# Transformer layer: multi-head attention, layer norm, quantised gated feed-forward, layer norm

A Trainium2 kernel in raw Bass, and a series of changes to it. Each change is traced through the code, then its result is given.

Five engine programs run side by side and are ordered only by explicit semaphores. Queries and keys are split into three bf16 parts and stacked by DMA into `stack[b]`, where nine row slots form the products and three more rows subtract the row maxima found by a first pass of score matmuls. Over 64 steps the tensor engine makes scores, scalar exponentiates them, and the value product accumulates in PSUM, while a three-bank ring carries the first pass, transposes and output projection. After a layer norm, 56 tiles compute the gate and up products in banks 4 to 7. The down product accumulates in banks 0 to 3, six tiles behind, and a second layer norm closes each block.

## The inputs

The reference program's inputs, by name, type and shape:

~~~text
L0_attn_x: float32 [2, 1024, 512]
L0_attn_Wqk_w: float32 [128, 512]
L0_attn_Wqk_b: float32 [128]
L0_attn_Wv_w: float32 [64, 512]
L0_attn_Wv_b: float32 [64]
L0_attn_Wo_w: float32 [512, 64]
L0_attn_Wo_b: float32 [512]
L0_ffn_gate_q: int32 [1792, 512]
L0_ffn_gate_s: float32 [1792, 4]
L0_ffn_up_q: int32 [1792, 512]
L0_ffn_up_s: float32 [1792, 4]
L0_ffn_down_q: int32 [512, 1792]
L0_ffn_down_s: float32 [512, 14]
~~~

## The kernel

This version passes the check below.

~~~python
from contextlib import ExitStack
import numpy as np
import concourse.bass as bass
from concourse import mybir
ALU = mybir.AluOpType
ACT = mybir.ActivationFunctionType
F32 = mybir.dt.float32
F16 = mybir.dt.float16
BF16 = mybir.dt.bfloat16
I32 = mybir.dt.int32
AX = mybir.AxisListType
P = 128
B, N, D = 2, 1024, 512
T = B * N
H, E = 8, 8
HD = H * E
I = 1792
C = D // P
G = I // P
TB = 512
NB = T // TB
BT = TB // P
KT = N // P
SLOTS = 12
KR = SLOTS * E
MROW = 9 * E
VC = 32
HG = 4
NG = H // HG
STEPS = NG * KT
ALL = NB * STEPS
FG = HG * BT * 2
FIRST = NB * NG * FG
AHEAD = FG + 14
TILES = NB * G
LAG = 6
NM = LAG + 2
EPS = 1e-5
WSCALE = 1024.0
MINUS_ONES = float(np.array([0xBF80BF80], np.uint32).view(np.float32)[0])
def build(nc, x, xT, wqkT, bqk, wvT, bv, woT, gq, gs, uq, us, dq, ds, out):
    ctx = ExitStack()
    with ctx:
        def sb(name, shape, dt):
            return ctx.enter_context(nc.sbuf_tensor(name, shape, dt))
        def sem(name):
            return ctx.enter_context(nc.semaphore(name))
        stack = [sb(f"stack{b}", [P, 2, H * N], BF16) for b in range(B)]
        ks = [stack[b][0:KR, 0, :].rearrange("p (h n) -> p h n", h=H) for b in range(B)]
        qs = [stack[b][0:KR, 1, :].rearrange("p (k h n) -> p k h n", k=N // TB, h=H) for b in range(B)]
        wd = stack[0][:, :, 0:G * D].bitcast(F16).rearrange("p s (g n) -> p s g n", g=G)
        mparts = stack[1][:, 0, 0:2 * NM * TB].bitcast(F16).rearrange("p (s k n) -> p s k n", s=2, k=NM)
        yt = stack[1][:, 1, 0:2 * BT * TB].bitcast(F32).rearrange("p (t n) -> p t n", t=BT)
        arena = sb("arena", [P, NB, C * TB], F32)
        xt = [arena[:, k, :].rearrange("p (c n) -> p c n", c=C) for k in range(2)]
        vst = [arena[:, 2 + b, :].rearrange("p (k h v) -> p k h v", k=KT, h=H) for b in range(B)]
        x1t = [arena[:, k, :].bitcast(F16).rearrange("p (s c n) -> p s c n", s=2, c=C) for k in range(NB)]
        x1 = sb("x1", [P, T // P, D], F32)
        qkf = x1[:, 8:10, :].rearrange("p a n -> p (a n)")
        res1 = x1[:, 10:12, :].rearrange("p a n -> p (a n)")
        part = [x1[:, 12 + i, :].bitcast(BF16) for i in range(3)]
        vtmp = x1[:, 15, :]
        wg = sb("wg", [P, C, I], F16)
        wu = sb("wu", [P, C, I], F16)
        pbuf = sb("pbuf", [P, 4, 2 * TB], F32)
        tmp = pbuf[:, :, :].rearrange("p a (b n) -> p (a b) n", b=2)
        ag, au, sg = [tmp[:, 0 + k, :] for k in range(2)], [tmp[:, 2 + k, :] for k in range(2)], \
            [tmp[:, 4 + k, :] for k in range(2)]
        dqs = sb("dqs", [P, 2, D], F16)
        dsb = sb("dsb", [P, 2, D], F32)
        bg, bu = [tmp[:, 6, :], dsb[:, 0, :]], [tmp[:, 7, :], dsb[:, 1, :]]
        w32 = sb("w32", [P, D], F32)
        sdr = sb("sdr", [G, D], F32)
        x32 = sb("x32", [P, C, D], F32)
        wqk_s = sb("wqk_s", [P, C, 2 * HD], F32)
        wv_s = sb("wv_s", [P, C, HD], F32)
        wo_s = sb("wo_s", [KR, D], F32)
        bqk_s = sb("bqk_s", [P, 1], F32)
        bv_s = sb("bv_s", [P, 1], F32)
        gs_s = sb("gs_s", [P, G, C], F32)
        us_s = sb("us_s", [P, G, C], F32)
        ident = sb("ident", [P, P], F32)
        mhalf = sb("mhalf", [P, BT], F32)
        warm = sb("warm", [P, 1], F32)
        avt = sb("avt", [P, 2, TB], F32)
        att = sb("att", [P, BT, KR], F32)
        attT = sb("attT", [KR, TB], F32)
        rec = sb("rec", [P, BT, HG], F32)
        mxh = sb("mxh", [P, 2, HG * BT, 2], F32)
        mx = sb("mx", [P, 2, HG * BT], F32)
        mres = sb("mres", [HG * BT, 2, P], F32)
        mp = sb("mp", [HG * BT, 2, 3, P], BF16)
        st = sb("st", [P, BT, 6], F32)
        mv = sb("mv", [P, BT, 2], F32)
        veps = sb("veps", [P, BT], F32)
        rstd = sb("rstd", [P, BT], F32)
        ps = ctx.enter_context(nc.psum_tensor("ps", [P, 8, TB], F32))
        bank = [ps[:, k, :] for k in range(8)]
        AVB, GUB = 6, 4
        RING, TAIL_RING = (4, 5, 7), (0, 1, 2)
        ds_scaled = nc.dram_tensor("ds_scaled", [G, D], F32, kind="Internal").ap()
        s_xt = [[sem(f"xt_loaded{k}_{c}") for c in range(C)] for k in range(2)]
        s_wqk = sem("qk_weights_loaded")
        s_bqk = sem("qk_bias_loaded")
        s_wv = sem("v_weights_loaded")
        s_wo = sem("out_weights_loaded")
        s_x = [sem(f"x_loaded{b}") for b in range(B)]
        s_gu = sem("gate_up_loaded")
        s_sc = sem("gate_up_scales_loaded")
        s_sdr = sem("down_scales_loaded")
        s_sds = sem("down_scales_multiplied")
        s_sdd = sem("down_scales_stored")
        s_dq = [sem(f"down_q_loaded{k}") for k in range(2)]
        s_dsb = [sem(f"down_scales_spread{k}") for k in range(2)]
        s_id = sem("identity_ready")
        s_fill = sem("stack_rows_filled")
        s_zero = sem("v_zeroed")
        s_const = sem("constants_set")
        s_proj = sem("projection_full")
        s_projr = sem("projection_read")
        s_vt = sem("v_transposed")
        s_vc = sem("v_placed")
        s_split = sem("qk_residual_ready")
        s_parts = sem("qk_parts_ready")
        s_stk = [sem(f"k_and_q_block0_stacked{b}") for b in range(B)]
        s_stp = sem("rest_of_k_stacked0")
        s_stq = [sem(f"q_block1_stacked{b}") for b in range(B)]
        s_rf = sem("ring_full")
        s_rr = {"dve": sem("ring_read_by_dve"), "act": sem("ring_read_by_act")}
        s_mxc = sem("maxima_combined")
        s_msp = sem("maxima_split")
        s_mrow = sem("max_parts_ready")
        s_mld = [sem(f"max_rows_in_stack{g}") for g in range(NG)]
        s_scf = sem("scores_full")
        s_exp = sem("exp_done")
        s_av = sem("av_step_done")
        s_ave = sem("av_evacuated")
        s_rec = sem("denominators_inverted")
        s_bn = sem("ln_stats_of_tile")
        s_st = sem("ln_mean_variance_ready")
        s_ve = sem("ln_variance_plus_eps")
        s_rstd = sem("ln_inverse_ready")
        s_x1 = sem("x1_ready")
        s_hi = sem("x1t_high_ready")
        s_lo = sem("x1t_low_ready")
        s_w32 = sem("down_weights_dequantised")
        s_wh = sem("down_weights_high_ready")
        s_wl = sem("down_weights_low_ready")
        s_guf = sem("gate_up_full")
        s_a0 = sem("even_group_scaled")
        s_gud = sem("odd_group_added")
        s_gsum = sem("gate_summed")
        s_usum = sem("up_summed")
        s_silu = sem("silu_done")
        s_mul = sem("inner_ready")
        s_mh = sem("inner_high_ready")
        s_ml = sem("inner_low_ready")
        s_dn = sem("down_tile_done")
        s_dnl = sem("down_last_bank_done")
        s_ye = sem("down_evacuated")
        s_y = sem("down_added")
        s_res = sem("result_ready")
        s_out = sem("output_stored")
        block = ctx.enter_context(nc.Block())
        def ring_at(n):
            first = [("first", AHEAD + 4 * n + j, 0) for j in range(4) if AHEAD + 4 * n + j < FIRST]
            other = []
            f, r = divmod(n + 3, KT)
            if r == 0 and f < NB * NG:
                other.append(("M", f, 0))
            f, r = divmod(n - 9, KT)
            if r == 0 and 0 <= f:
                other.append(("avT", f, 0))
            u, r = divmod(n - STEPS, STEPS)
            if 0 <= u < NB - 1:
                if r == 2:
                    other.append(("attT", u, 0))
                if r in WO_AT:
                    other.append(("wo", u, WO_AT.index(r)))
                if r in X1T_AT:
                    other.append(("x1T", u, X1T_AT.index(r)))
            return first[0:2] + other + first[2:4]
        WO_AT, X1T_AT = (4, 6, 7, 8), (12, 13, 14, 15)
        before = [("first", n, 0) for n in range(AHEAD)]
        before.insert(FG + 5, ("M", 0, 0))
        tail = [("avT", NB * NG - 1, 0), ("attT", NB - 1, 0)] + [("wo", NB - 1, k) for k in range(BT)] \
            + [None, None, None] + [("x1T", NB - 1, c) for c in range(C)]
        def tail_at(t, half):
            i = 2 * t + half
            return [tail[i]] if i < len(tail) and tail[i] else []
        ring_order = before + [use for n in range(ALL) for use in ring_at(n)]
        BEFORE_TAIL = len(ring_order)
        ring_order = ring_order + [use for use in tail if use]
        ring_index = {use: i for i, use in enumerate(ring_order)}
        def ring_bank(*use):
            i = ring_index[use]
            return bank[RING[i % 3] if i < BEFORE_TAIL else TAIL_RING[i % 3]]
        def ring_count(*use):
            return ring_index[use] + 1
        def reader(use):
            return "act" if use[0] in ("attT", "x1T") else "dve"
        read_counts = []
        for i, use in enumerate(ring_order):
            read_counts.append(1 + sum(reader(other) == reader(use) for other in ring_order[:i]))
        def wait_read(engine, *use):
            engine.wait_ge(s_rr[reader(use)], read_counts[ring_index[use]])
        def wait_ring_read(engine, end):
            for name in ("dve", "act"):
                engine.wait_ge(s_rr[name], sum(reader(use) == name for use in ring_order[:end]))
        def k_slot(engine, b, i, j, done):
            r = (3 * i + j) * E
            engine.dma_start(ks[b][r:r + E, :, :], part[j][HD:2 * HD, :]).then_inc(done, 16)
        def q_slot(engine, b, i, j, block):
            r = (3 * i + j) * E
            engine.dma_start(qs[b][r:r + E, block, :, :], part[i][0:HD, block * TB:(block + 1) * TB])\
                  .then_inc((s_stk, s_stq)[block][b], 16)
        @block.sync
        def _(sp):
            def load_xt(b):
                for k in range(2):
                    if b == 0 and k == 0:
                        sp.dma_start(wqk_s[:], wqkT).then_inc(s_wqk, 16)
                    for c in range(C):
                        q0 = (2 * b + k) * TB
                        sp.dma_start(xt[k][:, c, :], xT[c, :, q0:q0 + TB]).then_inc(s_xt[k][c], 16)
                    if b == 0 and k == 0:
                        sp.dma_start(bqk_s[:], bqk).then_inc(s_bqk, 16)
            load_xt(0)
            sp.dma_start(wv_s[:], wvT).then_inc(s_wv, 16)
            sp.dma_start(bv_s[:], bv).then_inc(s_wv, 16)
            sp.wait_ge(s_fill, 2)
            for i in range(3):
                sp.wait_ge(s_parts, i + 1)
                for j in range(3):
                    q_slot(sp, 0, i, j, 0)
            for j in range(3):
                sp.wait_ge(s_parts, 3 + j + 1)
                k_slot(sp, 0, 0, j, s_stk[0])
            sp.wait_ge(s_proj, 3)
            load_xt(1)
            for i in range(3):
                for j in range(3):
                    q_slot(sp, 0, i, j, 1)
            sp.dma_start(wo_s[:], woT).then_inc(s_wo, 16)
            def max_rows(f):
                u, g = divmod(f, NG)
                sp.wait_ge(s_mrow, f + 1)
                sp.wait_ge(s_rf, ring_count("first", (f + 1) * FG - 1, 0))
                b, k = divmod(u, N // TB)
                for i in range(3):
                    dst = qs[b][MROW + i:MROW + i + 1, k, g * HG:(g + 1) * HG, :]
                    sp.dma_start(dst, mp[:, f % 2, i, :]).then_inc(s_mld[g], 16)
            max_rows(0)
            sp.dma_start(gs_s[:], gs).then_inc(s_sc, 16)
            sp.dma_start(us_s[:], us).then_inc(s_sc, 16)
            sp.dma_start(sdr[:], ds).then_inc(s_sdr, 16)
            max_rows(1)
            sp.dma_start(x1[:, 0:8, :], x[0:8].rearrange("t p n -> p t n")).then_inc(s_x[0], 16)
            max_rows(2)
            max_rows(3)
            sp.wait_ge(s_stk[1], 16 * 18)
            sp.wait_ge(s_stq[1], 16 * 9)
            sp.wait_ge(s_vt, B)
            sp.dma_start(x1[:, 8:16, :], x[8:16].rearrange("t p n -> p t n")).then_inc(s_x[1], 16)
            for f in range(4, NB * NG):
                max_rows(f)
            for blk in range(NB - 1):
                sp.wait_ge(s_res, BT * (blk + 1))
                sp.dma_start(out[blk * BT:(blk + 1) * BT].rearrange("t p n -> p t n"),
                             x1[:, blk * BT:(blk + 1) * BT, :]).then_inc(s_out, 16)
            for t in range(T // P - BT, T // P):
                sp.wait_ge(s_res, t + 1)
                sp.dma_start(out[t], x1[:, t, :]).then_inc(s_out, 16)
            sp.wait_ge(s_out, 16 * (NB - 1 + BT))
        @block.gpsimd
        def _(pool):
            nc.gpsimd.memset(ident[:], 0.0).then_inc(s_id, 1)
            pool.wait_ge(s_id, 1)
            nc.gpsimd.affine_select(out=ident[:], in_=ident[:], compare_op=ALU.not_equal, fill=1.0, base=0,
                                    pattern=[[-1, P]], channel_multiplier=1).then_inc(s_id, 1)
            pool.wait_ge(s_id, 2)
            def fill(b):
                for k, value in enumerate((MINUS_ONES, 0.0)):
                    if 2 * b + k:
                        pool.wait_ge(s_fill, 2 * b + k)
                    nc.gpsimd.memset(stack[b][64:96, k, :].bitcast(F32), value).then_inc(s_fill, 1)
            fill(0)
            def inverse(n, tiles=slice(0, BT)):
                pool.wait_ge(s_st, n + 1)
                nc.gpsimd.tensor_scalar(veps[:, tiles], mv[:, tiles, 1], EPS, None, ALU.add).then_inc(s_ve, 1)
                pool.wait_ge(s_ve, n + 1)
                nc.gpsimd.tensor_tensor(rstd[:, tiles], veps[:, tiles], mhalf[:, tiles], ALU.pow).then_inc(s_rstd, 1)
            def load_down(g):
                if g >= 2:
                    pool.wait_ge(s_w32, g - 1)
                pool.dma_start(dqs[:, g % 2, :], dq[g]).then_inc(s_dq[g % 2], 16)
                pool.dma_start(dsb[:, g % 2, :], ds_scaled[g:g + 1, :].to_broadcast([P, D])).then_inc(s_dsb[g % 2], 16)
            def down_weights(g):
                if g + 1 < G:
                    load_down(g + 1)
                pool.wait_ge(s_dq[g % 2], 16 * (g // 2 + 1))
                pool.wait_ge(s_dsb[g % 2], 16 * (g // 2 + 1))
                if g:
                    pool.wait_ge(s_wl, g)
                else:
                    pool.wait_ge(s_fill, 4)
                nc.gpsimd.tensor_tensor(w32[:], dqs[:, g % 2, :], dsb[:, g % 2, :], ALU.mult).then_inc(s_w32, 1)
                if g == 0:
                    pool.wait_ge(s_scf, 2 * ALL // B)
                pool.wait_ge(s_w32, g + 1)
                nc.gpsimd.tensor_copy(wd[:, 0, g, :], w32[:]).then_inc(s_wh, 1)
                pool.wait_ge(s_wh, g + 1)
                nc.gpsimd.tensor_tensor(wd[:, 1, g, :], w32[:], wd[:, 0, g, :], ALU.subtract).then_inc(s_wl, 1)
                pool.wait_ge(s_wl, g + 1)
            for j in range(3):
                pool.wait_ge(s_parts, 3 + j + 1)
                for i in (1, 2):
                    k_slot(pool, 0, i, j, s_stp)
            pool.wait_ge(s_stk[0], 16 * 12)
            pool.wait_ge(s_stp, 16 * 6)
            for c in range(C):
                pool.dma_start(wg[:, c, :], gq[c]).then_inc(s_gu, 16)
                pool.dma_start(wu[:, c, :], uq[c]).then_inc(s_gu, 16)
            fill(1)
            pool.wait_ge(s_fill, 4)
            pool.wait_ge(s_projr, 5)
            pool.wait_ge(s_stq[0], 16 * 9)
            nc.gpsimd.tensor_copy(part[0], qkf).then_inc(s_parts, 1)
            pool.wait_ge(s_parts, 7)
            nc.gpsimd.tensor_tensor(res1, qkf, part[0], ALU.subtract).then_inc(s_split, 1)
            pool.wait_ge(s_split, 3)
            nc.gpsimd.tensor_copy(part[1], res1).then_inc(s_parts, 1)
            pool.wait_ge(s_parts, 8)
            nc.gpsimd.tensor_tensor(part[2], res1, part[1], ALU.subtract).then_inc(s_parts, 1)
            pool.wait_ge(s_parts, 9)
            for i in range(3):
                for j in range(3):
                    k_slot(pool, 1, i, j, s_stk[1])
                    q_slot(pool, 1, i, j, 0)
            for i in range(3):
                for j in range(3):
                    q_slot(pool, 1, i, j, 1)
            pool.wait_ge(s_sds, 1)
            pool.dma_start(ds_scaled, sdr[:]).then_inc(s_sdd, 16)
            pool.wait_ge(s_sdd, 16)
            def x1_low(u, c):
                pool.wait_ge(s_hi, u * C + c + 1)
                wait_read(pool, "x1T", u, c)
                nc.gpsimd.tensor_tensor(x1t[u][:, 1, c, :], x32[:, c, :], x1t[u][:, 0, c, :], ALU.subtract)\
                  .then_inc(s_lo, 1)
            inverse(0)
            load_down(0)
            for c in range(C):
                x1_low(0, c)
            for g in range(G):
                down_weights(g)
                if g == 3:
                    inverse(1)
                if g in (5, 6):
                    x1_low(1, 2 * (g - 5))
                    x1_low(1, 2 * (g - 5) + 1)
                if g == 10:
                    inverse(2)
            for c in range(C):
                x1_low(2, c)
            def inner_low(t):
                pool.wait_ge(s_mh, t + 1)
                if t:
                    pool.wait_ge(s_ml, t)
                if t >= NM:
                    pool.wait_ge(s_dn, t - NM + 1)
                nc.gpsimd.tensor_tensor(mparts[:, 1, t % NM, :], sg[t % 2], mparts[:, 0, t % NM, :],
                                        ALU.subtract).then_inc(s_ml, 1)
            def sums(t):
                for acc, half, summed, done in ((ag, bg, s_gsum, 3), (au, bu, s_usum, 4)):
                    pool.wait_ge(s_gud, 4 * t + done)
                    nc.gpsimd.tensor_tensor(acc[t % 2], acc[t % 2], half[t % 2], ALU.add).then_inc(summed, 1)
            for t in range(TILES + 1):
                blk, i = divmod(t, G)
                if t == 3:
                    inverse(NB - 1)
                if t:
                    inner_low(t - 1)
                if t < TILES:
                    sums(t)
                for half in range(2):
                    for use in tail_at(t, half):
                        if use[0] == "x1T":
                            x1_low(*use[1:])
                if t < TILES and blk and i == G - 1:
                    inverse(NB + blk - 1)
                if blk and t < TILES and LAG <= i < LAG + BT:
                    k = i - LAG
                    n = BT * (blk - 1) + k
                    pool.wait_ge(s_ye, n + 1)
                    nc.gpsimd.tensor_tensor(x1[:, n, :], yt[:, k, :], x1[:, n, :], ALU.add).then_inc(s_y, 1)
            for k in range(BT):
                inverse(2 * NB - 1 + k, slice(k, k + 1))
        @block.scalar
        def _(act):
            def project(b):
                for k in range(2):
                    act.wait_ge(s_proj, 3 * b + k + 1)
                    if b and k == 0:
                        act.wait_ge(s_parts, 6)
                    nc.scalar.activation(qkf[:, k * TB:(k + 1) * TB], bank[k], ACT.Identity, bias=bqk_s[:])\
                      .then_inc(s_projr, 1)
                act.wait_ge(s_proj, 3 * b + 3)
                if b:
                    act.wait_ge(s_vt, b)
                else:
                    act.wait_ge(s_wv, 32)
                nc.scalar.activation(vtmp, bank[2], ACT.Identity, bias=bv_s[:]).then_inc(s_projr, 1)
            def exps(n):
                for pair in range(2):
                    pi = 2 * n + pair
                    act.wait_ge(s_scf, pi + 1)
                    if n >= 2:
                        act.wait_ge(s_av, n - 1)
                    nc.scalar.activation(pbuf[:, pi % 4, :].rearrange("p (a n) -> p a n", a=2),
                                         ps[:, 2 * (pi % 2):2 * (pi % 2) + 2, :], ACT.Exp).then_inc(s_exp, 1)
            def av_out(f):
                act.wait_ge(s_av, (f + 1) * KT)
                if f >= 2:
                    act.wait_ge(s_rf, ring_count("avT", f - 2, 0))
                nc.scalar.activation(avt[:, f % 2, :], bank[AVB], ACT.Copy).then_inc(s_ave, 1)
            def x1_high(u, c):
                act.wait_ge(s_rf, ring_count("x1T", u, c))
                if u == 2:
                    act.wait_ge(s_av, 2 * STEPS)
                nc.scalar.activation(x1t[u][:, 0, c, :], ring_bank("x1T", u, c), ACT.Copy).then_inc(s_hi, 1)
                if u:
                    act.wait_ge(s_lo, C * (u - 1) + c + 1)
                nc.scalar.activation(x32[:, c, :], ring_bank("x1T", u, c), ACT.Copy).then_inc(s_rr["act"], 1)
            def att_out(u):
                act.wait_ge(s_rf, ring_count("attT", u, 0))
                nc.scalar.activation(attT[:], ring_bank("attT", u, 0)[0:KR, :], ACT.Copy).then_inc(s_rr["act"], 1)
            def ring_use(kind, u, k):
                if kind == "x1T":
                    x1_high(u, k)
                if kind == "attT":
                    att_out(u)
            act.wait_ge(s_const, 1)
            nc.scalar.activation(warm[:], mhalf[:, 0:1], ACT.Identity)
            act.wait_ge(s_bqk, 16)
            project(0)
            project(1)
            for n in range(ALL):
                exps(n)
                if n and n % KT == 0:
                    av_out(n // KT - 1)
                for use in ring_at(n):
                    ring_use(*use)
            av_out(NB * NG - 1)
            def silu(t):
                act.wait_ge(s_gsum, t + 1)
                if t >= 2:
                    act.wait_ge(s_ml, t - 1)
                nc.scalar.activation(sg[t % 2], ag[t % 2], ACT.Silu).then_inc(s_silu, 1)
            def inner_high(t):
                act.wait_ge(s_mul, t + 1)
                if t >= NM:
                    act.wait_ge(s_dn, t - NM + 1)
                nc.scalar.activation(mparts[:, 0, t % NM, :], sg[t % 2], ACT.Copy).then_inc(s_mh, 1)
            def down_out(k, blk):
                act.wait_ge(s_dn, G * (blk + 1))
                if blk:
                    act.wait_ge(s_y, BT * (blk - 1) + k + 1)
                nc.scalar.activation(yt[:, k, :], bank[k], ACT.Copy, scale=1.0 / WSCALE).then_inc(s_ye, 1)
            act.wait_ge(s_sc, 32)
            act.wait_ge(s_av, ALL)
            def scale_group(t, c):
                i = t % G
                for n, (dst, scl) in enumerate((((ag, bg)[c // 2], gs_s), ((au, bu)[c // 2], us_s))):
                    act.wait_ge(s_guf, 8 * t + 2 * c + n + 1)
                    if t >= 2:
                        act.wait_ge(((s_silu, s_mul), (s_gsum, s_usum))[c // 2][n], t - 1)
                    elif t == 1 and c:
                        act.wait_ge(s_w32, G)
                    nc.scalar.activation(dst[t % 2], bank[GUB + n], ACT.Copy, scale=scl[:, i, c:c + 1])\
                      .then_inc(s_a0, 1)
            for t in range(TILES + 1):
                blk, i = divmod(t, G)
                if t < TILES:
                    scale_group(t, 0)
                for use in tail_at(t, 0):
                    ring_use(*use)
                if t:
                    silu(t - 1)
                if t < TILES:
                    scale_group(t, 2)
                if t:
                    inner_high(t - 1)
                for use in tail_at(t, 1):
                    ring_use(*use)
                if t < TILES and blk and i == LAG - 1:
                    for k in range(BT):
                        down_out(k, blk - 1)
        @block.tensor
        def _(pe):
            def projections(b):
                def qk(k, c):
                    pe.wait_ge(s_xt[k][c], 16 * (b + 1))
                    if b and c == 0:
                        pe.wait_ge(s_projr, 3 * b)
                    mm = nc.tensor.matmul(bank[k], wqk_s[:, c, :], xt[k][:, c, :], start=(c == 0), stop=(c == C - 1))
                    if c == C - 1:
                        mm.then_inc(s_proj, 1)
                def v(c):
                    for k in range(2):
                        mm = nc.tensor.matmul(bank[2][k * HD:(k + 1) * HD, :], wv_s[:, c, :], xt[k][:, c, :],
                                              start=(c == 0), stop=(c == C - 1))
                    if c == C - 1:
                        mm.then_inc(s_proj, 1)
                def vt():
                    pe.wait_ge(s_projr, 3 * (b + 1))
                    if b:
                        pe.wait_ge(s_vc, 2 * b)
                    else:
                        pe.wait_ge(s_id, 2)
                    for t in range(BT):
                        mm = nc.tensor.transpose(bank[3][:, t * P:(t + 1) * P], vtmp[:, t * P:(t + 1) * P], ident[:])
                    mm.then_inc(s_vt, 1)
                return [(qk, k, c) for k in range(2) for c in range(C)] + [(v, c) for c in range(C)] + [(vt,)]
            def first_pass(n):
                u, r = divmod(n, H * BT * 2)
                h, r = divmod(r, BT * 2)
                qt, half = divmod(r, 2)
                b, k = divmod(u, N // TB)
                if n == 0:
                    pe.wait_ge(s_stk[0], 16 * 12)
                    pe.wait_ge(s_stp, 16 * 6)
                elif n % (4 * FG) == 0:
                    pe.wait_ge(s_stk[b], 16 * 18)
                elif n % (2 * FG) == 0:
                    pe.wait_ge(s_stq[b], 16 * 9)
                nc.tensor.matmul(ring_bank("first", n, 0), qs[b][:, k, h, qt * P:(qt + 1) * P],
                                 ks[b][:, h, half * TB:(half + 1) * TB], start=True, stop=True).then_inc(s_rf, 1)
            def ring_use(kind, u, k):
                if ring_index[kind, u, k] >= 3:
                    wait_read(pe, *ring_order[ring_index[kind, u, k] - 3])
                if (kind, u, k) == tail[0]:
                    pe.wait_ge(s_exp, 2 * ALL)
                dst = ring_bank(kind, u, k)
                if kind == "first":
                    first_pass(u)
                    return
                if kind == "M":
                    pe.wait_ge(s_mxc, u + 1)
                    mm = nc.tensor.transpose(dst[0:HG * BT, 0:P], mx[:, u % 2, :], ident[:])
                elif kind == "avT":
                    pe.wait_ge(s_ave, u + 1)
                    for t in range(BT):
                        mm = nc.tensor.transpose(dst[:, t * P:(t + 1) * P], avt[:, u % 2, t * P:(t + 1) * P], ident[:])
                elif kind == "attT":
                    wait_read(pe, "avT", NG * u + 1, 0)
                    for t in range(BT):
                        mm = nc.tensor.transpose(dst[0:KR, t * P:(t + 1) * P], att[:, t, :], ident[:])
                elif kind == "wo":
                    if k == 0:
                        pe.wait_ge(s_wo, 16)
                        wait_read(pe, "attT", u, 0)
                    mm = nc.tensor.matmul(dst, attT[:, k * P:(k + 1) * P], wo_s[:], start=True, stop=True)
                else:
                    pe.wait_ge(s_x1, u + 1)
                    for t in range(BT):
                        mm = nc.tensor.transpose(dst[:, t * P:(t + 1) * P], x1[:, u * BT + t, k * P:(k + 1) * P],
                                                 ident[:])
                mm.then_inc(s_rf, 1)
            def scores(n, pair):
                u, s = divmod(n, STEPS)
                g, kt = divmod(s, KT)
                b, k = divmod(u, N // TB)
                pi = 2 * n + pair
                if kt == 0 and pair == 0:
                    pe.wait_ge(s_mld[g], 16 * 3 * (u + 1))
                if pi >= 2:
                    pe.wait_ge(s_exp, pi - 1)
                elif pi == 0:
                    pe.wait_ge(s_vc, 2 * B)
                for j in range(2):
                    h = g * HG + 2 * pair + j
                    mm = nc.tensor.matmul(bank[2 * (pi % 2) + j], ks[b][:, h, kt * P:(kt + 1) * P],
                                          qs[b][:, k, h, :], start=True, stop=True)
                mm.then_inc(s_scf, 1)
            def av(n):
                u, s = divmod(n, STEPS)
                g, kt = divmod(s, KT)
                b = u * TB // N
                pe.wait_ge(s_exp, 2 * n + 2)
                if n == 0:
                    pe.wait_ge(s_vc, 2 * B)
                if kt == 0 and n:
                    pe.wait_ge(s_ave, n // KT)
                for j in range(HG):
                    mm = nc.tensor.matmul(bank[AVB][j * VC:(j + 1) * VC, :], vst[b][:, kt, g * HG + j, :],
                                          pbuf[:, (2 * n + j // 2) % 4, (j % 2) * TB:(j % 2 + 1) * TB],
                                          start=(kt == 0), stop=(kt == KT - 1))
                mm.then_inc(s_av, 1)
            def piece(p):
                p[0](*p[1:])
            pe.wait_ge(s_wqk, 16)
            for n, p in enumerate(projections(0)):
                if n == 2 * C:
                    pe.wait_ge(s_wv, 32)
                piece(p)
            later = projections(1)
            for n, use in enumerate(before):
                ring_use(*use)
                if n >= 8 and n % 2 and later:
                    piece(later.pop(0))
            for n in range(ALL):
                uses = ring_at(n)
                late = 2 if len(uses) >= 4 else 0
                scores(n, 0)
                for use in uses[0:1]:
                    ring_use(*use)
                scores(n, 1)
                for use in uses[1:len(uses) - late]:
                    ring_use(*use)
                if n:
                    av(n - 1)
                for use in uses[max(1, len(uses) - late):]:
                    ring_use(*use)
            av(ALL - 1)
            def down(t):
                blk, i = divmod(t, G)
                pe.wait_ge(s_ml, t + 1)
                if t == 0:
                    pe.wait_ge(s_wl, G)
                    wait_ring_read(pe, len(ring_order))
                if i == 0 and blk:
                    pe.wait_ge(s_ye, BT * blk)
                for k in range(BT):
                    for n, (a, w) in enumerate(((0, 0), (0, 1), (1, 0))):
                        mm = nc.tensor.matmul(bank[k], mparts[:, a, t % NM, k * P:(k + 1) * P], wd[:, w, i, :],
                                              start=(i == 0 and n == 0), stop=(i == G - 1 and n == 2))
                    if t == TILES - 1:
                        mm.then_inc(s_dnl, 1)
                if t < TILES - 1:
                    mm.then_inc(s_dn, 1)
            pe.wait_ge(s_gu, 16 * 2 * C)
            wait_ring_read(pe, BEFORE_TAIL)
            for t in range(TILES + LAG):
                blk, i = divmod(t, G)
                if t < TILES and i == 0:
                    pe.wait_ge(s_hi, C * (blk + 1))
                    pe.wait_ge(s_lo, C * (blk + 1))
                if t < TILES:
                    for j in range(8):
                        c, n = divmod(j, 2)
                        w = (wg, wu)[n]
                        if j >= 4 or t:
                            pe.wait_ge((s_a0, s_gud)[c % 2], 4 * t + 2 * (c // 2) + n - 1)
                        elif j == AVB - GUB:
                            pe.wait_ge(s_ave, NB * NG)
                        for a in range(2):
                            mm = nc.tensor.matmul(bank[GUB + j % 4], w[:, c, i * P:(i + 1) * P], x1t[blk][:, a, c, :],
                                                  start=(a == 0), stop=(a == 1))
                        mm.then_inc(s_guf, 1)
                        if j in (2, 6):
                            for use in tail_at(t, j // 4):
                                ring_use(*use)
                if t >= LAG:
                    down(t - LAG)
        @block.vector
        def _(dve):
            nc.vector.memset(mhalf[:], -0.5).then_inc(s_const, 1)
            nc.vector.memset(att[:], 0.0).then_inc(s_zero, 1)
            nc.vector.memset(arena[:, 2:4, :], 0.0).then_inc(s_zero, 1)
            dve.wait_ge(s_zero, 2)
            nc.vector.memset(att[:, :, HD:HD + 1], 1.0)
            for b in range(B):
                nc.vector.memset(vst[b][:, :, :, E:E + 1], float(HD) ** 0.5)
            def split(k):
                cols = slice(k * TB, (k + 1) * TB)
                dve.wait_ge(s_projr, k + 1)
                nc.vector.tensor_copy(part[0][:, cols], qkf[:, cols]).then_inc(s_parts, 1)
                dve.wait_ge(s_parts, 3 * k + 1)
                nc.vector.tensor_tensor(res1[:, cols], qkf[:, cols], part[0][:, cols], ALU.subtract)\
                  .then_inc(s_split, 1)
                dve.wait_ge(s_split, k + 1)
                nc.vector.tensor_copy(part[1][:, cols], res1[:, cols]).then_inc(s_parts, 1)
                dve.wait_ge(s_parts, 3 * k + 2)
                nc.vector.tensor_tensor(part[2][:, cols], res1[:, cols], part[1][:, cols], ALU.subtract)\
                  .then_inc(s_parts, 1)
            def place_v(b):
                dve.wait_ge(s_vt, b + 1)
                for k in range(2):
                    src = bank[3].rearrange("p (t k h e) -> p t k h e", t=BT, k=2, h=H)[:, :, k, :, :]
                    nc.vector.tensor_copy(vst[b][:, k * BT:(k + 1) * BT, :, 0:E], src).then_inc(s_vc, 1)
            def reduce(n):
                f, r = divmod(n, HG * BT * 2)
                qh, half = divmod(r, 2)
                dve.wait_ge(s_rf, ring_count("first", n, 0))
                nc.vector.tensor_reduce(mxh[:, f % 2, qh, half:half + 1], ring_bank("first", n, 0), AX.X, ALU.max)\
                  .then_inc(s_rr["dve"], 1)
            def combine(f):
                wait_read(dve, "first", (f + 1) * FG - 1, 0)
                if f >= 2:
                    dve.wait_ge(s_rf, ring_count("M", f - 2, 0))
                nc.vector.tensor_tensor(mx[:, f % 2, :], mxh[:, f % 2, :, 0], mxh[:, f % 2, :, 1], ALU.max)\
                  .then_inc(s_mxc, 1)
            def split_max(f):
                dve.wait_ge(s_rf, ring_count("M", f, 0))
                if f >= 2:
                    dve.wait_ge(s_mld[f % NG], 16 * 3 * (f // NG))
                rows = ring_bank("M", f, 0)[0:HG * BT, 0:P]
                nc.vector.tensor_copy(mp[:, f % 2, 0, :], rows).then_inc(s_msp, 1)
                dve.wait_ge(s_msp, 3 * f + 1)
                nc.vector.tensor_tensor(mres[:, 0, :], rows, mp[:, f % 2, 0, :], ALU.subtract).then_inc(s_rr["dve"], 1)
                wait_read(dve, "M", f, 0)
                nc.vector.tensor_copy(mp[:, f % 2, 1, :], mres[:, 0, :]).then_inc(s_msp, 1)
                dve.wait_ge(s_msp, 3 * f + 2)
                nc.vector.tensor_tensor(mres[:, 1, :], mres[:, 0, :], mp[:, f % 2, 1, :], ALU.subtract)\
                  .then_inc(s_msp, 1)
                dve.wait_ge(s_msp, 3 * f + 3)
                nc.vector.tensor_copy(mp[:, f % 2, 2, :], mres[:, 1, :]).then_inc(s_mrow, 1)
            def normalise(f):
                dve.wait_ge(s_rf, ring_count("avT", f, 0))
                g = f % NG
                src = ring_bank("avT", f, 0).rearrange("p (t h v) -> p t h v", t=BT, h=HG)
                nc.vector.reciprocal(rec[:], src[:, :, :, E]).then_inc(s_rec, 1)
                dve.wait_ge(s_rec, f + 1)
                dst = att[:, :, g * HG * E:(g + 1) * HG * E].rearrange("p t (h e) -> p t h e", h=HG)
                nc.vector.tensor_tensor(dst, src[:, :, :, 0:E], rec[:].unsqueeze(3).to_broadcast([P, BT, HG, E]),
                                        ALU.mult).then_inc(s_rr["dve"], 1)
            def add_attention(u, t):
                dve.wait_ge(s_rf, ring_count("wo", u, t))
                if t == 0:
                    dve.wait_ge(s_x[u * TB // N], 16)
                x1_t = x1[:, u * BT + t, :]
                nc.vector.tensor_tensor(x1_t, ring_bank("wo", u, t), x1_t, ALU.add).then_inc(s_rr["dve"], 1)
                wait_read(dve, "wo", u, t)
                nc.vector.bn_stats(st[:, t, :], x1_t).then_inc(s_bn, 1)
            def mean_variance(n):
                dve.wait_ge(s_bn, BT * (n + 1))
                for t in range(BT):
                    op = nc.vector.bn_aggr(mv[:, t, :], st[:, t, :])
                op.then_inc(s_st, 1)
            def apply(n, done):
                blk = n % NB
                dve.wait_ge(s_rstd, n + 1)
                for t in range(BT):
                    x1_t = x1[:, blk * BT + t, :]
                    op = nc.vector.tensor_scalar(x1_t, x1_t, mv[:, t, 0:1], rstd[:, t:t + 1], ALU.subtract, ALU.mult)
                    if done is s_res:
                        op.then_inc(s_res, 1)
                if done is not s_res:
                    op.then_inc(done, 1)
            split(0)
            split(1)
            place_v(0)
            def ring_use(kind, u, k):
                if kind == "first":
                    reduce(u)
                    if (u + 1) % FG == 0:
                        combine(u // FG)
                elif kind == "M":
                    split_max(u)
                elif kind == "avT":
                    normalise(u)
                elif kind == "wo":
                    add_attention(u, k)
            for n, use in enumerate(before):
                ring_use(*use)
                if n == AHEAD - 2:
                    place_v(1)
            for n in range(ALL):
                for use in ring_at(n):
                    ring_use(*use)
                if n == 12:
                    dve.wait_ge(s_sdr, 16)
                    nc.vector.tensor_scalar(sdr[:], sdr[:], WSCALE, None, ALU.mult).then_inc(s_sds, 1)
                if n > STEPS and n % STEPS == 8:
                    mean_variance(n // STEPS - 1)
                if n > STEPS and n % STEPS == 10:
                    apply(n // STEPS - 1, s_x1)
            def product(t):
                dve.wait_ge(s_silu, t + 1)
                dve.wait_ge(s_usum, t + 1)
                nc.vector.tensor_tensor(sg[t % 2], sg[t % 2], au[t % 2], ALU.mult).then_inc(s_mul, 1)
            def stats(blk, t):
                dve.wait_ge(s_y, BT * blk + t + 1)
                nc.vector.bn_stats(st[:, t, :], x1[:, blk * BT + t, :]).then_inc(s_bn, 1)
            for t in range(TILES + 1):
                blk, i = divmod(t, G)
                for c in (1, 3):
                    for n, (acc, scl) in enumerate((((ag, bg)[c // 2], gs_s), ((au, bu)[c // 2], us_s))):
                        if t < TILES:
                            dve.wait_ge(s_guf, 8 * t + 2 * c + n + 1)
                            dve.wait_ge(s_a0, 4 * t + c + n)
                            nc.vector.scalar_tensor_tensor(out=acc[t % 2], in0=bank[GUB + 2 + n],
                                                           scalar=scl[:, i, c:c + 1], in1=acc[t % 2],
                                                           op0=ALU.mult, op1=ALU.add).then_inc(s_gud, 1)
                    for use in tail_at(t, c // 2):
                        ring_use(*use)
                    if c == 1 and t:
                        product(t - 1)
                if t == 2:
                    mean_variance(NB - 1)
                if t == 3:
                    apply(NB - 1, s_x1)
                if t < TILES and blk and LAG + 3 <= i < LAG + 3 + BT:
                    stats(blk - 1, i - LAG - 3)
                if t < TILES and blk and i == LAG + 2 + BT:
                    mean_variance(NB + blk - 1)
                if blk >= 2 and i == 0:
                    apply(NB + blk - 2, s_res)
            for k in range(BT):
                n = (NB - 1) * BT + k
                dve.wait_ge(s_dnl, k + 1)
                nc.vector.scalar_tensor_tensor(out=x1[:, n, :], in0=bank[k], scalar=1.0 / WSCALE, in1=x1[:, n, :],
                                               op0=ALU.mult, op1=ALU.add).then_inc(s_y, 1)
                stats(NB - 1, k)
                dve.wait_ge(s_bn, BT * (2 * NB - 1) + k + 1)
                nc.vector.bn_aggr(mv[:, k, :], st[:, k, :]).then_inc(s_st, 1)
            for k in range(BT):
                x1_t = x1[:, (NB - 1) * BT + k, :]
                dve.wait_ge(s_rstd, 2 * NB + k)
                nc.vector.tensor_scalar(x1_t, x1_t, mv[:, k, 0:1], rstd[:, k:k + 1], ALU.subtract, ALU.mult)\
                  .then_inc(s_res, 1)
def kernel(L0_attn_x, L0_attn_Wqk_w, L0_attn_Wqk_b, L0_attn_Wv_w, L0_attn_Wv_b, L0_attn_Wo_w, L0_attn_Wo_b,
           L0_ffn_gate_q, L0_ffn_gate_s, L0_ffn_up_q, L0_ffn_up_s, L0_ffn_down_q, L0_ffn_down_s):
    import concourse.bacc as bacc
    from concourse.bass_utils import run_bass_kernel_spmd
    x = np.asarray(L0_attn_x).reshape(T, D)
    wqk, bqk = np.asarray(L0_attn_Wqk_w), np.asarray(L0_attn_Wqk_b)
    wqk = wqk.reshape(H, E, 2, D).transpose(2, 1, 0, 3).reshape(2 * HD, D)
    bqk = bqk.reshape(H, E, 2).transpose(2, 1, 0).reshape(2 * HD, 1)
    bv = np.asarray(L0_attn_Wv_b)
    wo = np.zeros((KR, D), np.float32)
    wo[0:HD] = np.asarray(L0_attn_Wo_w).T
    wo[HD] = np.asarray(L0_attn_Wo_b)
    arrays = {
        "x": x.reshape(T // P, P, D),
        "xT": x.T.reshape(C, P, T),
        "wqkT": wqk.T.reshape(C, P, 2 * HD).transpose(1, 0, 2),
        "bqk": bqk,
        "wvT": np.asarray(L0_attn_Wv_w).T.reshape(C, P, HD).transpose(1, 0, 2),
        "bv": np.concatenate([bv, bv]).reshape(2 * HD, 1),
        "woT": wo,
        "gq": np.asarray(L0_ffn_gate_q).T.reshape(C, P, I),
        "gs": np.asarray(L0_ffn_gate_s).reshape(G, P, C).transpose(1, 0, 2),
        "uq": np.asarray(L0_ffn_up_q).T.reshape(C, P, I),
        "us": np.asarray(L0_ffn_up_s).reshape(G, P, C).transpose(1, 0, 2),
        "dq": np.asarray(L0_ffn_down_q).T.reshape(G, P, D),
        "ds": np.asarray(L0_ffn_down_s).T,
    }
    arrays = {name: np.ascontiguousarray(a) for name, a in arrays.items()}
    nc = bacc.Bacc("TRN2", target_bir_lowering=False, num_devices=1)
    args = [nc.dram_tensor(name, a.shape, mybir.dt.from_np(a.dtype), kind="ExternalInput").ap()
            for name, a in arrays.items()]
    out = nc.dram_tensor("out", (T // P, P, D), F32, kind="ExternalOutput").ap()
    build(nc, *args, out)
    r = run_bass_kernel_spmd(nc, [arrays], core_ids=[0])
    return r.results[0]["out"].reshape(B, N, D)
~~~

## The check

Each version is built for the chip and then run in the instruction-level simulator with its race detector on. The run must end, and the outputs must be finite and agree with the reference within bounds. A version can fail by a data race (a PSUM bank conflict among them), a semaphore race, a deadlock, NaN or inf, wrong values, a read of memory that it has not written, or a refusal by the build. The simulator fills memory that was never written with NaN and refuses most reads of bytes that still belong to an earlier tile.

## Change 1, to the kernel above

~~~diff
--- before.py
+++ after.py
@@ -34,6 +34,7 @@
 AHEAD = FG + 14
 TILES = NB * G
 LAG = 6
+LAST = 3
 NM = LAG + 2
 EPS = 1e-5
 WSCALE = 1024.0
@@ -123,7 +124,7 @@
         s_split = sem("qk_residual_ready")
         s_parts = sem("qk_parts_ready")
         s_stk = [sem(f"k_and_q_block0_stacked{b}") for b in range(B)]
-        s_stp = sem("rest_of_k_stacked0")
+        s_stp = sem("rest_stacked0")
         s_stq = [sem(f"q_block1_stacked{b}") for b in range(B)]
         s_rf = sem("ring_full")
         s_rr = {"dve": sem("ring_read_by_dve"), "act": sem("ring_read_by_act")}
@@ -210,10 +211,10 @@
         def k_slot(engine, b, i, j, done):
             r = (3 * i + j) * E
             engine.dma_start(ks[b][r:r + E, :, :], part[j][HD:2 * HD, :]).then_inc(done, 16)
-        def q_slot(engine, b, i, j, block):
+        def q_slot(engine, b, i, j, block, done):
             r = (3 * i + j) * E
             engine.dma_start(qs[b][r:r + E, block, :, :], part[i][0:HD, block * TB:(block + 1) * TB])\
-                  .then_inc((s_stk, s_stq)[block][b], 16)
+                  .then_inc(done, 16)
         @block.sync
         def _(sp):
             def load_xt(b):
@@ -231,16 +232,17 @@
             sp.wait_ge(s_fill, 2)
             for i in range(3):
                 sp.wait_ge(s_parts, i + 1)
-                for j in range(3):
-                    q_slot(sp, 0, i, j, 0)
+                for j in range(2):
+                    q_slot(sp, 0, i, j, 0, s_stk[0])
             for j in range(3):
                 sp.wait_ge(s_parts, 3 + j + 1)
-                k_slot(sp, 0, 0, j, s_stk[0])
+                for i in range(2):
+                    k_slot(sp, 0, i, j, s_stk[0])
             sp.wait_ge(s_proj, 3)
             load_xt(1)
             for i in range(3):
                 for j in range(3):
-                    q_slot(sp, 0, i, j, 1)
+                    q_slot(sp, 0, i, j, 1, s_stq[0])
             sp.dma_start(wo_s[:], woT).then_inc(s_wo, 16)
             def max_rows(f):
                 u, g = divmod(f, NG)
@@ -312,10 +314,13 @@
                 pool.wait_ge(s_wh, g + 1)
                 nc.gpsimd.tensor_tensor(wd[:, 1, g, :], w32[:], wd[:, 0, g, :], ALU.subtract).then_inc(s_wl, 1)
                 pool.wait_ge(s_wl, g + 1)
+            pool.wait_ge(s_fill, 2)
+            for i in range(3):
+                pool.wait_ge(s_parts, i + 1)
+                q_slot(pool, 0, i, 2, 0, s_stp)
             for j in range(3):
                 pool.wait_ge(s_parts, 3 + j + 1)
-                for i in (1, 2):
-                    k_slot(pool, 0, i, j, s_stp)
+                k_slot(pool, 0, 2, j, s_stp)
             pool.wait_ge(s_stk[0], 16 * 12)
             pool.wait_ge(s_stp, 16 * 6)
             for c in range(C):
@@ -336,10 +341,10 @@
             for i in range(3):
                 for j in range(3):
                     k_slot(pool, 1, i, j, s_stk[1])
-                    q_slot(pool, 1, i, j, 0)
+                    q_slot(pool, 1, i, j, 0, s_stk[1])
             for i in range(3):
                 for j in range(3):
-                    q_slot(pool, 1, i, j, 1)
+                    q_slot(pool, 1, i, j, 1, s_stq[1])
             pool.wait_ge(s_sds, 1)
             pool.dma_start(ds_scaled, sdr[:]).then_inc(s_sdd, 16)
             pool.wait_ge(s_sdd, 16)
@@ -632,13 +637,14 @@
                 if i == 0 and blk:
                     pe.wait_ge(s_ye, BT * blk)
                 for k in range(BT):
-                    for n, (a, w) in enumerate(((0, 0), (0, 1), (1, 0))):
-                        mm = nc.tensor.matmul(bank[k], mparts[:, a, t % NM, k * P:(k + 1) * P], wd[:, w, i, :],
-                                              start=(i == 0 and n == 0), stop=(i == G - 1 and n == 2))
-                    if t == TILES - 1:
-                        mm.then_inc(s_dnl, 1)
-                if t < TILES - 1:
-                    mm.then_inc(s_dn, 1)
+                    mm = down_bank(t, k)
+                mm.then_inc(s_dn, 1)
+            def down_bank(t, k):
+                i = t % G
+                for n, (a, w) in enumerate(((0, 0), (0, 1), (1, 0))):
+                    mm = nc.tensor.matmul(bank[k], mparts[:, a, t % NM, k * P:(k + 1) * P], wd[:, w, i, :],
+                                          start=(i == 0 and n == 0), stop=(i == G - 1 and n == 2))
+                return mm
             pe.wait_ge(s_gu, 16 * 2 * C)
             wait_ring_read(pe, BEFORE_TAIL)
             for t in range(TILES + LAG):
@@ -661,8 +667,13 @@
                         if j in (2, 6):
                             for use in tail_at(t, j // 4):
                                 ring_use(*use)
-                if t >= LAG:
+                if LAG <= t < TILES + LAG - LAST:
                     down(t - LAG)
+            pe.wait_ge(s_ml, TILES)
+            for k in range(BT):
+                for t in range(TILES - LAST, TILES):
+                    mm = down_bank(t, k)
+                mm.then_inc(s_dnl, 1)
         @block.vector
         def _(dve):
             nc.vector.memset(mhalf[:], -0.5).then_inc(s_const, 1)
@@ -738,15 +749,15 @@
                 for t in range(BT):
                     op = nc.vector.bn_aggr(mv[:, t, :], st[:, t, :])
                 op.then_inc(s_st, 1)
-            def apply(n, done):
+            def apply(n, done, tiles=range(BT)):
                 blk = n % NB
                 dve.wait_ge(s_rstd, n + 1)
-                for t in range(BT):
+                for t in tiles:
                     x1_t = x1[:, blk * BT + t, :]
                     op = nc.vector.tensor_scalar(x1_t, x1_t, mv[:, t, 0:1], rstd[:, t:t + 1], ALU.subtract, ALU.mult)
                     if done is s_res:
                         op.then_inc(s_res, 1)
-                if done is not s_res:
+                if done is not s_res and t == BT - 1:
                     op.then_inc(done, 1)
             split(0)
             split(1)
@@ -774,8 +785,9 @@
                     nc.vector.tensor_scalar(sdr[:], sdr[:], WSCALE, None, ALU.mult).then_inc(s_sds, 1)
                 if n > STEPS and n % STEPS == 8:
                     mean_variance(n // STEPS - 1)
-                if n > STEPS and n % STEPS == 10:
-                    apply(n // STEPS - 1, s_x1)
+                if n > STEPS and n % STEPS in (10, 11):
+                    half = n % STEPS - 10
+                    apply(n // STEPS - 1, s_x1, range(2 * half, 2 * half + 2))
             def product(t):
                 dve.wait_ge(s_silu, t + 1)
                 dve.wait_ge(s_usum, t + 1)
~~~

This change redistributes batch 0's stacking DMAs between the sync and gpsimd queues, runs the last three down tiles bank by bank, and splits the pre-FFN `apply` over two steps. Two things are to be checked: whether the waits on `s_stk[0]` and `s_stp` cover every slot `first_pass` reads, and whether every wait on `s_dn`, `s_dnl` and `s_ml` fits the new `down_bank` order.

Batch 0's first block needs nine query slots and nine key slots. The sync queue issues six queries (`j` 0 and 1) and six keys (`i` 0 and 1) on `s_stk[0]`. The gpsimd queue issues three queries (`j` 2) and three keys (`i` 2) on `s_stp`. The waits for `16 * 12` and `16 * 6` are thus full totals. Rows 64 to 71 are written from gpsimd behind `pool.wait_ge(s_fill, 2)`, and each source part is covered by its `s_parts` count.

`down` runs for tiles 0 to 52, so `s_dn` reaches 53; the largest waits on it are 48 (`t - NM + 1`) and 42 (`G * (blk + 1)`). `s_ml` gets 56 increments, which `pe.wait_ge(s_ml, TILES)` needs. The last loop adds tiles 53 to 55 with `start` false from `mparts` slots 5 to 7, which no later tile rewrites. The Trainium skill's TensorE page has matmuls complete in program order, so `s_dnl` at `k + 1` means bank `k` is finished.

`apply` increments `s_x1` only at `t == BT - 1`: for the first three blocks in step 11, ahead of their first `x1T` use in step 12, and for the last block in its whole call at the end of vector's tile 3.

Verdict: it passes the check.

Result: the version passed the check.

## Change 2, to the kernel above

~~~diff
--- before.py
+++ after.py
@@ -81,7 +81,6 @@
         us_s = sb("us_s", [P, G, C], F32)
         ident = sb("ident", [P, P], F32)
         mhalf = sb("mhalf", [P, BT], F32)
-        warm = sb("warm", [P, 1], F32)
         avt = sb("avt", [P, 2, TB], F32)
         att = sb("att", [P, BT, KR], F32)
         attT = sb("attT", [KR, TB], F32)
@@ -101,7 +100,6 @@
         ds_scaled = nc.dram_tensor("ds_scaled", [G, D], F32, kind="Internal").ap()
         s_xt = [[sem(f"xt_loaded{k}_{c}") for c in range(C)] for k in range(2)]
         s_wqk = sem("qk_weights_loaded")
-        s_bqk = sem("qk_bias_loaded")
         s_wv = sem("v_weights_loaded")
         s_wo = sem("out_weights_loaded")
         s_x = [sem(f"x_loaded{b}") for b in range(B)]
@@ -180,11 +178,11 @@
                 if r in X1T_AT:
                     other.append(("x1T", u, X1T_AT.index(r)))
             return first[0:2] + other + first[2:4]
-        WO_AT, X1T_AT = (4, 6, 7, 8), (12, 13, 14, 15)
+        WO_AT, X1T_AT = (4, 6, 7, 8), (11, 12, 14, 15)
         before = [("first", n, 0) for n in range(AHEAD)]
         before.insert(FG + 5, ("M", 0, 0))
         tail = [("avT", NB * NG - 1, 0), ("attT", NB - 1, 0)] + [("wo", NB - 1, k) for k in range(BT)] \
-            + [None, None, None] + [("x1T", NB - 1, c) for c in range(C)]
+            + [None, None] + [("x1T", NB - 1, c) for c in range(C)]
         def tail_at(t, half):
             i = 2 * t + half
             return [tail[i]] if i < len(tail) and tail[i] else []
@@ -224,7 +222,7 @@
                         q0 = (2 * b + k) * TB
                         sp.dma_start(xt[k][:, c, :], xT[c, :, q0:q0 + TB]).then_inc(s_xt[k][c], 16)
                     if b == 0 and k == 0:
-                        sp.dma_start(bqk_s[:], bqk).then_inc(s_bqk, 16)
+                        sp.dma_start(bqk_s[:], bqk).then_inc(s_wqk, 16)
             load_xt(0)
             sp.dma_start(wv_s[:], wvT).then_inc(s_wv, 16)
             sp.dma_start(bv_s[:], bv).then_inc(s_wv, 16)
@@ -235,7 +233,8 @@
                     q_slot(sp, 0, i, j, 0)
             for j in range(3):
                 sp.wait_ge(s_parts, 3 + j + 1)
-                k_slot(sp, 0, 0, j, s_stk[0])
+                for i in range(2):
+                    k_slot(sp, 0, i, j, s_stk[0])
             sp.wait_ge(s_proj, 3)
             load_xt(1)
             for i in range(3):
@@ -279,12 +278,11 @@
             nc.gpsimd.affine_select(out=ident[:], in_=ident[:], compare_op=ALU.not_equal, fill=1.0, base=0,
                                     pattern=[[-1, P]], channel_multiplier=1).then_inc(s_id, 1)
             pool.wait_ge(s_id, 2)
-            def fill(b):
+            for b in range(B):
                 for k, value in enumerate((MINUS_ONES, 0.0)):
                     if 2 * b + k:
                         pool.wait_ge(s_fill, 2 * b + k)
                     nc.gpsimd.memset(stack[b][64:96, k, :].bitcast(F32), value).then_inc(s_fill, 1)
-            fill(0)
             def inverse(n, tiles=slice(0, BT)):
                 pool.wait_ge(s_st, n + 1)
                 nc.gpsimd.tensor_scalar(veps[:, tiles], mv[:, tiles, 1], EPS, None, ALU.add).then_inc(s_ve, 1)
@@ -314,14 +312,12 @@
                 pool.wait_ge(s_wl, g + 1)
             for j in range(3):
                 pool.wait_ge(s_parts, 3 + j + 1)
-                for i in (1, 2):
-                    k_slot(pool, 0, i, j, s_stp)
-            pool.wait_ge(s_stk[0], 16 * 12)
-            pool.wait_ge(s_stp, 16 * 6)
+                k_slot(pool, 0, 2, j, s_stp)
+            pool.wait_ge(s_stk[0], 16 * 15)
+            pool.wait_ge(s_stp, 16 * 3)
             for c in range(C):
                 pool.dma_start(wg[:, c, :], gq[c]).then_inc(s_gu, 16)
                 pool.dma_start(wu[:, c, :], uq[c]).then_inc(s_gu, 16)
-            fill(1)
             pool.wait_ge(s_fill, 4)
             pool.wait_ge(s_projr, 5)
             pool.wait_ge(s_stq[0], 16 * 9)
@@ -408,8 +404,6 @@
                 act.wait_ge(s_proj, 3 * b + 3)
                 if b:
                     act.wait_ge(s_vt, b)
-                else:
-                    act.wait_ge(s_wv, 32)
                 nc.scalar.activation(vtmp, bank[2], ACT.Identity, bias=bv_s[:]).then_inc(s_projr, 1)
             def exps(n):
                 for pair in range(2):
@@ -440,9 +434,9 @@
                     x1_high(u, k)
                 if kind == "attT":
                     att_out(u)
+            act.wait_ge(s_wqk, 32)
+            act.wait_ge(s_wv, 32)
             act.wait_ge(s_const, 1)
-            nc.scalar.activation(warm[:], mhalf[:, 0:1], ACT.Identity)
-            act.wait_ge(s_bqk, 16)
             project(0)
             project(1)
             for n in range(ALL):
@@ -528,8 +522,8 @@
                 qt, half = divmod(r, 2)
                 b, k = divmod(u, N // TB)
                 if n == 0:
-                    pe.wait_ge(s_stk[0], 16 * 12)
-                    pe.wait_ge(s_stp, 16 * 6)
+                    pe.wait_ge(s_stk[0], 16 * 15)
+                    pe.wait_ge(s_stp, 16 * 3)
                 elif n % (4 * FG) == 0:
                     pe.wait_ge(s_stk[b], 16 * 18)
                 elif n % (2 * FG) == 0:
@@ -599,7 +593,7 @@
                 mm.then_inc(s_av, 1)
             def piece(p):
                 p[0](*p[1:])
-            pe.wait_ge(s_wqk, 16)
+            pe.wait_ge(s_wqk, 32)
             for n, p in enumerate(projections(0)):
                 if n == 2 * C:
                     pe.wait_ge(s_wv, 32)
~~~

This change merges `s_bqk` into `s_wqk`, drops the warm-up activation, fills both stacks at the start, moves three `k_slot` DMAs to the sync queue, and shifts `x1T` uses earlier. Two things are to be checked: whether the new thresholds on `s_wqk`, `s_stk[0]` and `s_stp` cover all the data they guard, and whether `s_x1` can be reached before the earlier `x1T` uses without a circular wait.

`wqk_s` and `bqk_s` add 16 each to `s_wqk`; scalar and tensor both wait for 32. Scalar's `s_wv` wait for 32 precedes both `project` calls. Nine queries and six keys (`i` 0 and 1) of batch 0 count on `s_stk[0]`, three keys (`i` 2) on `s_stp`; both readers wait for `16 * 15` and `16 * 3`, the full totals. Gpsimd's key rows 64 to 71 follow its wait for `s_fill` at 3, which covers both sides of `stack[0]`; `stack[1]` is covered by `pool.wait_ge(s_fill, 4)`.

In the step loop a block's first `x1T` use moves to step 11 of the next block's 16. `apply` is issued at the end of step 10, fed by `mean_variance` at step 8 and gpsimd's `inverse`, and none of these needs a ring use of step 11. `inverse(0)` precedes `down_weights`. `inverse(1)` follows `x1_low(0, c)`, whose transposes end at step 31, and `down_weights` calls whose one wait on tensor is `s_scf` at 64, met at step 31, before step 43. `inverse(2)` follows `x1_low(1, c)`, whose transposes end at step 47. In the tail, `apply(NB - 1, s_x1)` ends vector's tile 3 and the first `x1T` stands in tile 4.

Verdict: it passes the check.

Result: the version passed the check.

## Change 3, on top of change 1

~~~diff
--- before.py
+++ after.py
@@ -314,7 +314,6 @@
                 pool.wait_ge(s_wh, g + 1)
                 nc.gpsimd.tensor_tensor(wd[:, 1, g, :], w32[:], wd[:, 0, g, :], ALU.subtract).then_inc(s_wl, 1)
                 pool.wait_ge(s_wl, g + 1)
-            pool.wait_ge(s_fill, 2)
             for i in range(3):
                 pool.wait_ge(s_parts, i + 1)
                 q_slot(pool, 0, i, 2, 0, s_stp)
@@ -488,6 +487,9 @@
                 blk, i = divmod(t, G)
                 if t < TILES:
                     scale_group(t, 0)
+                if t < TILES and blk and i == LAG:
+                    down_out(2, blk - 1)
+                    down_out(3, blk - 1)
                 for use in tail_at(t, 0):
                     ring_use(*use)
                 if t:
@@ -499,8 +501,8 @@
                 for use in tail_at(t, 1):
                     ring_use(*use)
                 if t < TILES and blk and i == LAG - 1:
-                    for k in range(BT):
-                        down_out(k, blk - 1)
+                    down_out(0, blk - 1)
+                    down_out(1, blk - 1)
         @block.tensor
         def _(pe):
             def projections(b):
@@ -749,15 +751,15 @@
                 for t in range(BT):
                     op = nc.vector.bn_aggr(mv[:, t, :], st[:, t, :])
                 op.then_inc(s_st, 1)
-            def apply(n, done, tiles=range(BT)):
+            def apply(n, done):
                 blk = n % NB
                 dve.wait_ge(s_rstd, n + 1)
-                for t in tiles:
+                for t in range(BT):
                     x1_t = x1[:, blk * BT + t, :]
                     op = nc.vector.tensor_scalar(x1_t, x1_t, mv[:, t, 0:1], rstd[:, t:t + 1], ALU.subtract, ALU.mult)
                     if done is s_res:
                         op.then_inc(s_res, 1)
-                if done is not s_res and t == BT - 1:
+                if done is not s_res:
                     op.then_inc(done, 1)
             split(0)
             split(1)
@@ -785,9 +787,8 @@
                     nc.vector.tensor_scalar(sdr[:], sdr[:], WSCALE, None, ALU.mult).then_inc(s_sds, 1)
                 if n > STEPS and n % STEPS == 8:
                     mean_variance(n // STEPS - 1)
-                if n > STEPS and n % STEPS in (10, 11):
-                    half = n % STEPS - 10
-                    apply(n // STEPS - 1, s_x1, range(2 * half, 2 * half + 2))
+                if n > STEPS and n % STEPS == 10:
+                    apply(n // STEPS - 1, s_x1)
             def product(t):
                 dve.wait_ge(s_silu, t + 1)
                 dve.wait_ge(s_usum, t + 1)
~~~

This change removes gpsimd's wait on `s_fill` before its batch 0 `q_slot` DMAs, moves `down_out` for banks 2 and 3 one tile later, and makes `apply` whole again. Two things are to be checked: whether scalar reaches the later `down_out` calls without needing matmuls held behind `s_ye`, and whether the zero fill of `stack[0]` is ordered before the `q_slot` write to rows 64 to 71.

In tile `14 * blk + 6` scalar runs `scale_group(t, 0)` and then `down_out` for banks 2 and 3. These wait for `s_dn` at `14 * blk`, which tensor signals at the end of its previous tile. Tensor waits for `s_ye` at `4 * blk` only after all eight products of the tile, and those need from this tile of scalar's only `scale_group(t, 0)`. This place closes, and `apply` still increments `s_x1` after its fourth row.

`fill(0)` issues two memsets on partitions 64 to 95 of `stack[0]`. The one for side 1, value 0.0, is issued after `s_fill` reaches 1, so gpsimd has waited for the side 0 memset only. Next it waits for `s_parts` at 1, 2 and 3, counts that vector raises without looking at `s_fill`, and issues `q_slot(pool, 0, i, 2, 0, s_stp)`.

For `i` = 2 the slot is r = (3 * 2 + 2) * 8 = 64: query rows 64 to 71, on side 1, inside the memset's range. The `s_fill` wait for 2 on the sync queue does not hold gpsimd's DMA. Two writes of the same bytes are unordered, and the zeros may land over the queries.

Verdict: it fails with a data race.

Result: the version failed with a data race.

~~~text
RaceCondition: Single-core race (core 0)
WRITE(stack0) without proper synchronization with prior op WRITE(stack0) which is Pool instruction #9, but this WRITE is only synchronized with Pool instructions through #8. The current op is SDMA packets on SWDGE queue 0 (qPoolDynamic) engines 0,1,2,3,4,5,6,7 (#2 on engine 0).
Prior Instruction I-175 :  PL Memset wait:S[stack_rows_filled]>=1 out=[dt.float32@stack0_set+528384:[[8192, 32], [1, 4096]]] mode=Const constant=0  update:S[stack_rows_filled]++1
Current Instruction I-181 :  PL DMACopy wait:S[qk_parts_ready]>=3 out=[dt.bfloat16@stack0_set+1056768:[[16384, 8], [512, 8], [1, 512]]] in=[dt.bfloat16@x1_set+14336:[[16384, 64], [1, 1], [1, 512]]] queue=qPoolDynamic mode=Copy oob_is_err=True cce_op=AluOpType.bypass single_packet=False ant_dge_precooked=False  update:S[rest_stacked0]+=16
~~~
